# A change to a kernel

A Trainium2 kernel in raw Bass. Each change is traced through the code before it is run; then its result is given, and at the end why.

## The inputs

From the reference program:

~~~python
kernel_name = 'mk_xattn_ffn_d2_seqx_r4_d2b562'
~~~

The reference program's inputs, by name, type and shape:

~~~text
x: float32 [16, 128, 256]
ctx_1024: float32 [16, 128, 256]
L0_xattn_Wq: float32 [256, 256]
L0_xattn_Wk: float32 [256, 256]
L0_xattn_Wv: float32 [256, 256]
L0_xattn_Wo: float32 [256, 256]
L0_ffn_ln1_g: float32 [256]
L0_ffn_ln1_b: float32 [256]
L0_ffn_w1: float32 [1024, 256]
L0_ffn_b1: float32 [1024]
L0_ffn_ln2_g: float32 [1024]
L0_ffn_ln2_b: float32 [1024]
L0_ffn_w2: float32 [256, 1024]
L0_ffn_b2: float32 [256]
L1_xattn_ifgate_w: float32 [16, 768]
L1_xattn_ifgate_b: float32 [16]
L1_xattn_outnorm_w: float32 [256]
L1_ffn_weight: float32 [256, 256]
L1_ffn_gate_w: float32 [8, 256]
L1_ffn_lora_U: float32 [8, 16, 256]
L1_ffn_lora_V: float32 [8, 256, 16]
~~~

## The kernel

This version passes the check below. Parts that the changes do not touch are left out, as marked.

~~~python
from contextlib import ExitStack
import concourse.bass as bass
from concourse import mybir
F32 = mybir.dt.float32
BF16 = mybir.dt.bfloat16
ALU = mybir.AluOpType
ACT = mybir.ActivationFunctionType
AX_X = mybir.AxisListType.X
NB, S, D = 16, 128, 256
KC = D // 128
H0, DH0 = 16, 16
H1, DH1 = 8, 32
F = 1024
FC = F // 128
E, R = 8, 16
ER = E * R
NM = D + ER + E
EPS = 1e-5
MAGIC = 12582912.0
PARTS = 3
STACK = 6 * DH0
SHIFT = STACK + H0
LOADED = 6 * 16
STORED = 2 * 16
GP = 2
SETS = 3
NG = NB // GP
SETS_STORED = [len(range(i, NG, SETS)) * STORED for i in range(SETS)]
class Turn:
    def __init__(self, b, slot, used):
        self.b, self.slot, self.used = b, slot, used
def peeled(t, n, unroll, stages):
    return [Turn(b, b % unroll, b // unroll) if 0 <= b < n else None for b in range(t, t - stages, -1)]
def pipeline(eng, n, unroll, stages, turn, head=4, first=0, tail=True):
    for t in range(first, n + stages - 1 if tail else n):
        turn(*peeled(t, n, unroll, stages))
def done(eng, sem, at, count, per=1, extra=0):
    if isinstance(at.b, int) and per * (at.b + count) + extra <= 0:
        return
    eng.wait_ge(sem, (at.b + count) * per + extra)
class Chain:
    def __init__(self, eng, sem, per):
        self.eng, self.sem, self.per = eng, sem, per
    def start(self, at):
        self.base, self.n = at.b * self.per, 0
    def mark(self, ins):
        self.n += 1
        ins.then_inc(self.sem, 1)
        return self.base + self.n
    def link(self, ins):
        self.eng.wait_ge(self.sem, self.mark(ins))
    def end(self):
        assert self.n == self.per, (self.n, self.per)
def build(nc, A):
    ctx = ExitStack()
    with ctx:
        def sb(name, shape, dt=F32):
            return ctx.enter_context(nc.sbuf_tensor(name, shape, dt))
        def sem(name):
            return ctx.enter_context(nc.semaphore(name))
        scr_q = nc.dram_tensor("scr_q", [NG, PARTS, GP, 128, KC * S], BF16, kind="Internal").ap()
        scr_k = nc.dram_tensor("scr_k", [NG, PARTS, GP, 128, KC * S], BF16, kind="Internal").ap()
        X = sb("X", [128, NB, D])
        CTXT = sb("CTXT", [128, KC, NB * S])
        QT = sb("QT", [128, KC, NB * S])
# ... lines 66 to 76 left out
        identf = sb("identf", [128, 128]); identb = sb("identb", [128, 128], BF16)
# ... lines 78 to 101 left out
        PS = ctx.enter_context(nc.psum_tensor("PS", [128, 8, 512], F32))
# ... lines 103 to 125 left out
        def chunks(w):
            return w.rearrange("(c p) n -> p c n", p=128)
# ... lines 128 to 149 left out
        PRET = w1f[:].rearrange("p c n -> p (c n)")[0:2 * H1, :]
        l_c = sem("l_chain"); l_w = sem("l_variance_ready"); l_r = sem("l_rstd_ready"); l_p = sem("l_affine_chain")
        def l_links(b):
            return 5 * min(b, NB - 2) + 7 * max(0, b - (NB - 2))
# ... lines 154 to 179 left out
        vx2 = [sb(f"vx2{i}", [128, H1, 64]) for i in range(2)]
        dT = [lnT[i][:].rearrange("p c t -> p (c t)") for i in range(2)]
        smT = [lnb[i][:].rearrange("p c t -> p (c t)") for i in range(2)]
        yTc = sb("yTc", [128, 512]); yc = [sb(f"yc{i}", [128, H1, DH1 + 1]) for i in range(2)]; den = sb("den", [128, H1, 4])
        hd = [sb(f"hd{i}", [128, D]) for i in range(2)]
        hv = [hd[i][:].rearrange("p (h e) -> p h e", h=H1) for i in range(2)]
        hsq = [sb(f"hsq{i}", [128, D]) for i in range(2)]
        ms = [sb(f"ms{i}", [128, H1]) for i in range(2)]; rr = [sb(f"rr{i}", [128, H1]) for i in range(2)]
        c_ld = [sem(f"c_loaded{i}") for i in range(2)]
        c_z = sem("c_zeroed")
        c_arg = sem("c_log_d_ready"); c_s = sem("c_scores_ready"); c_d = sem("c_d_ready")
        c_sm = sem("c_weights_ready"); c_pv = sem("c_pv_done"); c_yT = sem("c_yT_ready")
        c_t4 = sem("c_y_transposed"); c_ch = sem("c_norm_chain")
        c_ms = sem("c_meansq_ready"); c_sq = sem("c_squares_ready"); c_y = sem("c_y_ready"); c_yg = sem("c_gained_ready")
        c_rr = sem("c_rrms_ready"); c_x = sem("c_x_updated"); c_hd = sem("c_heads_ready")
        nd = sb("nd", [128, D]); xT = [sb(f"xT{i}", [128, KC, S]) for i in range(2)]
        smd = [sb(f"smd{i}", [128, 16]) for i in range(2)]; ginv = sb("ginv", [128, 1])
        eD = sb("eD", [128, E])
        esum = sb("esum", [128, 1])
        gt = sb("gt", [128, ER]); gtT = [sb(f"gtT{i}", [ER, S]) for i in range(2)]; ngm = sb("ngm", [128, 1])
        outb = [rest[i][:, 0:D] for i in range(2)]
        d_c1 = sem("d_ln_chain"); d_w = sem("d_variance_ready"); d_r = sem("d_rstd_ready"); d_p = sem("d_power_ready")
        d_n = sem("d_ln_ready"); d_t = sem("d_ln_transposed"); d_xT = sem("d_xT_ready")
        d_m = sem("d_products_done"); d_mx = sem("d_gate_max_ready"); d_e = sem("d_gate_exp_ready")
        d_c2 = sem("d_gate_chain"); d_g = sem("d_gated_ready"); d_gt = sem("d_gated_transposed")
        d_gT = sem("d_gatedT_ready"); d_l = sem("d_lora_done"); d_o = sem("d_out_ready"); d_b = sem("d_base_added")
        d_st = [sem(f"d_stored{i}") for i in range(2)]
        def gt_bank(b):
            return 5 if b == NB - 5 else 6
        base_bank = NB * [7]
        gate_bank = NB * [7]
        base_bank[NB - 4:] = [3, 7, 5, 2]
        gate_bank[NB - 4:] = [4, 2, 4, 0]
        block = ctx.enter_context(nc.Block())
        @block.sync
        def _(sp):
            def load_group(g):
                rows_g, cols_g = slice(g * GP, (g + 1) * GP), slice(g * GP * S, (g + 1) * GP * S)
                sp.dma_start(X[:, rows_g, :], x_v[:, rows_g, :]).then_inc(p_x[g], 16)
                sp.dma_start(CTXT[:, :, cols_g], ctxT_v[:, :, cols_g]).then_inc(p_c[g], 16)
            def load_weights(part):
                if part == 0:
                    sp.dma_start(rows[:, 0:4 * D], A["rows"][0:4 * D].partition_broadcast(128)).then_inc(s_rows, 16)
                elif part == 1:
                    sp.dma_start(w1f[:], chunks(A["w1T"])).then_inc(s_w12[0], 16)
                elif part == 2:
                    sp.dma_start(w2f[:], chunks(A["w2T"])).then_inc(s_w12[1], 16)
                elif part == 3:
                    sp.dma_start(rows[:, 4 * D:], A["rows"][4 * D:].partition_broadcast(128)).then_inc(s_rows2, 16)
                else:
                    sp.dma_start(wg[:], chunks(A["wg"])).then_inc(s_w, 16)
# ... lines 231 to 268 left out
            load_stacks(Turn(3, 3, 0))
            def turn_a(f, _b, _c):
                if f and not (isinstance(f.b, int) and f.b < 4):
                    load_stacks(f)
                if f and f.b in (2, 5, 6, 8, 9):
                    load_weights((2, 5, 6, 8, 9).index(f.b))
            pipeline(sp, NB, 4, 3, turn_a, head=8)
            sp.wait_ge(c_z, 1)
            def load_c(at):
                done(sp, c_pv, at, -1)
                sp.dma_start(vx2[at.slot % 2][:, :, 0:DH1],
                             A["ctx"][at.b].rearrange("t (h e) -> t h e", h=H1)).then_inc(c_ld[at.slot % 2], 16)
            def store_out(at):
                sp.wait_ge(d_o, at.b + 1)
                sp.dma_start(A["out"][at.b], outb[at.slot % 2]).then_inc(d_st[at.slot % 2], 16)
            def turn_cd(n, _a, _b, _c, _e, d):
                if n:
                    load_c(n)
                if d:
                    store_out(d)
            pipeline(sp, NB, 4, 6, turn_cd)
            for i in range(2):
                sp.wait_ge(d_st[i], 16 * NB // 2)
        @block.gpsimd
        def _(pool):
# ... lines 294 to 399 left out
            for tau in range(2, NB + 8):
# ... lines 401 to 404 left out
                elif tau == 6:
                    residual(Turn(NB - 1, 3, 3))
            def gained(b):
                pool.wait_ge(c_y, b.b + 1)
                done(pool, c_x, b, -1)
                gp.tensor_tensor(hv[b.slot % 2], yc[b.slot % 2][:, :, 0:DH1],
                                 gain.rearrange("p (h e) -> p h e", h=H1), ALU.mult).then_inc(c_yg, 1)
            def row_power(c):
                z = smd[c.slot % 2]
                pool.wait_ge(d_w, c.b + 1)
                done(pool, d_n, c, -1)
                gp.tensor_tensor(z[:, 3:4], z[:, 2:3], mhalf[:, 0:1], ALU.pow).then_inc(d_p, 1)
                pool.wait_ge(d_p, c.b + 1)
                gp.tensor_tensor(z[:, 5:6], z[:, 4:5], z[:, 3:4], ALU.mult).then_inc(d_r, 1)
            def head_power(b):
                pool.wait_ge(c_ms, b.b + 1)
                gp.tensor_tensor(rr[b.slot % 2][:], ms[b.slot % 2][:], mhalf[:], ALU.pow).then_inc(c_rr, 1)
            def turn_cd(_n, _a, b, c, _e, _d):
                if b:
                    gained(b)
                if c:
                    row_power(c)
                if b:
                    head_power(b)
            pipeline(pool, NB, 4, 6, turn_cd, tail=False)
            b13, b14, b15 = [Turn(b, b % 4, b // 4) for b in range(NB - 3, NB)]
            gained(b14)
            row_power(b13)
            gained(b15)
            head_power(b14)
            head_power(b15)
            row_power(b14)
            row_power(b15)
        @block.vector
        def _(dve):
            v = nc.vector
            def take_wait(i=0):
                v.memset(spare[:, i:i + 1], 0.0)
            c1 = Chain(dve, p_st, 2)
# ... lines 444 to 510 left out
                def start(self, at):
                    self.base, self.n, self.per = l_links(at.b), 0, l_links(at.b + 1) - l_links(at.b)
# ... lines 513 to 527 left out
            def update(c):
                dve.wait_ge(a_o, c.b + 1)
                v.tensor_tensor(X[:, c.b, :], PS[:, 7, 256:512], X[:, c.b, :], ALU.add).then_inc(a_x, 1)
# ... lines 531 to 732 left out
            def weights(a, n):
                if n == 0:
                    dve.wait_ge(c_s, a.b + 1)
                    done(dve, c_pv, a, 0)
                dve.wait_ge(c_d, a.b * 2 + n + 1)
                v.scalar_tensor_tensor(out=smT[n].rearrange("p (j t) -> p j t", j=4),
                                       in0=PS[:, 2:6, n * 128:(n + 1) * 128], scalar=SC1,
                                       in1=dT[n].rearrange("p (j t) -> p j t", j=4),
                                       op0=ALU.mult, op1=ALU.mult).then_inc(c_sm, 1)
            def gate_max(d):
                dve.wait_ge(d_m, d.b + 1)
                v.tensor_reduce(ngm[:], PS[:, gate_bank[d.b], D + ER:NM], AX_X, ALU.max, negate=True).then_inc(d_mx, 1)
            def gated(d):
                k2.start(d)
                dve.wait_ge(d_e, d.b + 1)
                d_inv = k2.mark(v.reciprocal(ginv[:], esum[:]))
                done(dve, d_gt, d, 0)
                dve.wait_ge(d_c2, d_inv)
                v.scalar_tensor_tensor(out=gt[:].rearrange("p (e r) -> p e r", e=E),
                                       in0=PS[:, gate_bank[d.b], D:D + ER].rearrange("p (e r) -> p e r", e=E),
                                       scalar=ginv[:], in1=eD[:].unsqueeze(2).to_broadcast([128, E, R]),
                                       op0=ALU.mult, op1=ALU.mult).then_inc(d_g, 1)
                k2.end()
            def heads(c):
                dve.wait_ge(c_yg, c.b + 1)
                dve.wait_ge(c_rr, c.b + 1)
                v.tensor_tensor(hv[c.slot % 2], hv[c.slot % 2],
                                rr[c.slot % 2][:].unsqueeze(2).to_broadcast([128, H1, DH1]), ALU.mult).then_inc(c_hd, 1)
            def new_rows(c):
                dve.wait_ge(c_hd, c.b + 1)
                v.tensor_tensor(X[:, c.b, :], hd[c.slot % 2][:], X[:, c.b, :], ALU.add).then_inc(c_x, 1)
            def finish(d):
                dve.wait_ge(d_l, d.b + 1)
                if d.b >= 2:
                    dve.wait_ge(d_st[d.slot % 2], d.b // 2 * 16)
                v.tensor_tensor(outb[d.slot % 2], PS[:, base_bank[d.b], 0:D], X[:, d.b, :], ALU.add).then_inc(d_o, 1)
            def norms(b, c, between=None):
                if b:
                    cc.start(b)
                    yb_l = yc[b.slot % 2][:, :, DH1]
                    dve.wait_ge(c_y, b.b + 1)
                    done(dve, c_ms, b, 0)
                    b_neg = cc.mark(v.scalar_tensor_tensor(out=den[:, :, 0], in0=yb_l, scalar=-1.0, in1=EM[:, b.b, :],
                                                           op0=ALU.mult, op1=ALU.max))
                if c:
                    k1.start(c)
                    zc = smd[c.slot % 2]
                    dve.wait_ge(c_x, c.b + 1)
                    take_wait()
                    c_bn = k1.mark(v.bn_stats(zc[:, 8:14], X[:, c.b, :]))
                if b:
                    dve.wait_ge(c_ch, b_neg)
                    b_abs = cc.mark(v.tensor_tensor(den[:, :, 1], den[:, :, 0], yb_l, ALU.max))
                if c:
                    dve.wait_ge(d_c1, c_bn)
                    done(dve, d_r, c, -1)
                    take_wait()
                    c_var = k1.mark(v.bn_aggr(zc[:, 0:2], zc[:, 8:14]))
                if b:
                    dve.wait_ge(c_ch, b_abs)
                    b_den = cc.mark(v.tensor_scalar(den[:, :, 2], den[:, :, 1], 5e-5, None, ALU.add))
                if c:
                    dve.wait_ge(d_c1, c_var)
                    v.tensor_scalar(zc[:, 4:5], zc[:, 0:1], -1.0, None, ALU.mult)
                    v.tensor_scalar(zc[:, 2:3], zc[:, 1:2], EPS, None, ALU.add).then_inc(d_w, 1)
                    k1.end()
                if between:
                    finish(between)
                if b:
                    dve.wait_ge(c_ch, b_den)
                    b_floor = cc.mark(v.scalar_tensor_tensor(out=den[:, :, 3], in0=den[:, :, 2], scalar=1e-6, in1=den[:, :, 2],
                                                             op0=ALU.mult, op1=ALU.mult))
                    dve.wait_ge(c_sq, b.b + 1)
                    b_sum = cc.mark(v.tensor_reduce(den[:, :, 0], hsq[b.slot % 2][:].rearrange("p (h e) -> p h e", h=H1),
                                                    AX_X, ALU.add))
                    done(dve, c_rr, b, -1)
                    dve.wait_ge(c_ch, b_sum)
                    v.scalar_tensor_tensor(out=ms[b.slot % 2][:], in0=den[:, :, 0], scalar=1.0 / DH1, in1=den[:, :, 3],
                                           op0=ALU.mult, op1=ALU.add).then_inc(c_ms, 1)
                    cc.end()
            def turn_cd(_n, a, b, c, _e, d):
                if d:
                    gate_max(d)
                    gated(d)
                if a:
                    weights(a, 0)
                    weights(a, 1)
                    if a.b == 0:
                        dve.wait_ge(g_sel, 2)
                        v.tensor_copy(MPARTS[:, 1:4, :], PS[:, 7, 0:3 * S].rearrange("p (g s) -> p g s", g=3)).then_inc(g_MR, 1)
                if c:
                    heads(c)
                if d:
                    finish(d)
                if c:
                    new_rows(c)
                norms(b, c)
            pipeline(dve, NB, 4, 6, turn_cd, tail=False)
            b11, b12, b13, b14, b15 = [Turn(b, b % 4, b // 4) for b in range(NB - 5, NB)]
            weights(b15, 0)
            weights(b15, 1)
            gate_max(b11)
            heads(b13)
            new_rows(b13)
            gated(b11)
            norms(b14, b13)
            gate_max(b12)
            norms(b15, None)
            gated(b12)
            finish(b11)
            heads(b14)
            new_rows(b14)
            gate_max(b13)
            norms(None, b14)
            heads(b15)
            new_rows(b15)
            gated(b13)
            norms(None, b15)
            finish(b12)
            gate_max(b14)
            gated(b14)
            finish(b13)
            gate_max(b15)
            dve.wait_ge(d_e, NB)
            dve.wait_ge(d_gt, NB - 1)
            v.tensor_tensor(gt[:].rearrange("p (e r) -> p e r", e=E),
                            PS[:, gate_bank[NB - 1], D:D + ER].rearrange("p (e r) -> p e r", e=E),
                            eD[:].unsqueeze(2).to_broadcast([128, E, R]), ALU.mult).then_inc(d_g, 1)
            v.reciprocal(ginv[:], esum[:]).then_inc(d_c2, 1)
            dve.wait_ge(d_m, NB + 1)
            dve.wait_ge(d_st[1], (NB - 1) // 2 * 16)
            v.tensor_tensor(outb[1], PS[:, base_bank[NB - 1], 0:D], X[:, NB - 1, :], ALU.add).then_inc(d_b, 1)
            finish(b14)
            dve.wait_ge(d_c2, NB)
            dve.wait_ge(d_b, 1)
            dve.wait_ge(d_l, NB)
            v.scalar_tensor_tensor(out=outb[1], in0=PS[:, 3, 0:D], scalar=ginv[:], in1=outb[1],
                                   op0=ALU.mult, op1=ALU.add).then_inc(d_o, 1)
        @block.scalar
        def _(act):
            s = nc.scalar
            def place_ones(i):
                s.activation(kst[i][STACK:SHIFT, :, :], identf[STACK:SHIFT, STACK:SHIFT].unsqueeze(2).to_broadcast([H0, H0, S]),
                             ACT.Copy)
# ... lines 877 to 879 left out
            def turn_p(_st, f, b):
                def high(n, ready, bank, buf):
                    act.wait_ge(ready, b.b + 1)
                    flat = [buf[b.b % SETS][:, i].rearrange("p j (c t) -> p j c t", c=KC) for i in range(2)]
                    s.activation(flat[0], PS[:, bank + b.slot % 2, :].rearrange("p (c j t) -> p j c t", c=KC, j=GP),
                                 ACT.Copy).then_inc(p_hi, 1)
                    return flat[1]
                def middle(n, mid):
                    act.wait_ge(p_rest, b.b * 2 + n + 1)
                    s.activation(mid, rest[n][:].rearrange("p (j c t) -> p j c t", j=GP, c=KC), ACT.Copy).then_inc(p_mid, 1)
# ... lines 890 to 930 left out
                def exp(hg):
                    act.wait_ge(a_s2, b.b * 4 + hg + 1)
                    done(act, a_pv, b, -1, 4, hg + 1)
                    s.activation(pT[:, hg, :], PS[:, hg % 2, :], ACT.Exp, scale=float(DH0) ** -0.5).then_inc(a_e, 1)
                def values(f):
                    act.wait_ge(a_vm, f.b + 1)
                    done(act, a_pv, f, -1, 4)
                    s.activation(vx[f.slot % 2][:, :, 0:DH0], PS[:, 4, 0:256].rearrange("p (h e) -> p h e", h=H0),
                                 ACT.Copy).then_inc(a_v, 1)
# ... lines 940 to 1044 left out
            s.activation(EM[:].rearrange("p b h -> p (b h)"), Mt[:], ACT.Exp).then_inc(g_act, 1)
            def exp(n, half):
                act.wait_ge(c_arg, n.b * 2 + half + 1)
                done(act, c_sm, n, -1, 2, half + 1)
                if n.b == 0 and half == 0:
                    act.wait_ge(g_A, 1)
                for j in range(4):
                    cols, h = slice(j * 128, (j + 1) * 128), 4 * half + j
                    last = s.activation(dT[half][:, cols], PS[:, half, cols], ACT.Exp, scale=1.0, bias=Atok[:, n.b, h:h + 1])
                last.then_inc(c_d, 1)
            def gate_exp(d):
                act.wait_ge(d_mx, d.b + 1)
                done(act, d_g, d, 0)
                done(act, d_c2, d, 0)
                s.activation(eD[:], PS[:, gate_bank[d.b], D + ER:NM], ACT.Exp, bias=ngm[:], accum_out=esum[:]).then_inc(d_e, 1)
            def head_values(b):
                act.wait_ge(c_t4, b.b + 1)
                done(act, c_yg, b, -1)
                done(act, c_ms, b, -1)
                s.activation(yc[b.slot % 2][:], PS[:, 0, :].rearrange("p (h e) -> p h e", h=H1)[:, :, 0:DH1 + 1],
                             ACT.Copy).then_inc(c_y, 1)
                act.wait_ge(c_y, b.b + 1)
                s.activation(hsq[b.slot % 2][:].rearrange("p (h e) -> p h e", h=H1), yc[b.slot % 2][:, :, 0:DH1],
                             ACT.Square).then_inc(c_sq, 1)
            def row_columns(e):
                act.wait_ge(d_t, e.b + 1)
                done(act, d_m, e, 0)
                s.activation(xT[e.slot % 2][:].rearrange("p c t -> p (c t)"), PS[:, 1, 0:256], ACT.Copy).then_inc(d_xT, 1)
            def gated_columns(d):
                act.wait_ge(d_gt, d.b + 1)
                done(act, d_l, d, -1)
                s.activation(gtT[d.slot % 2][:], PS[:, gt_bank(d.b), 0:128], ACT.Copy).then_inc(d_gT, 1)
            def value_columns(a):
                act.wait_ge(c_pv, a.b + 1)
                done(act, c_t4, a, 0)
                s.activation(yTc[:], PS[:, 6, :], ACT.Copy).then_inc(c_yT, 1)
            def normed_rows(c):
                act.wait_ge(d_r, c.b + 1)
                done(act, d_t, c, 0)
                s.activation(nd[:], X[:, c.b, :], ACT.Identity, scale=smd[c.slot % 2][:, 3:4],
                             bias=smd[c.slot % 2][:, 5:6]).then_inc(d_n, 1)
            def turn_cd(n, a, b, c, e, d):
                if d:
                    gate_exp(d)
                if b:
                    head_values(b)
                if e:
                    row_columns(e)
                if d:
                    gated_columns(d)
                if n:
                    exp(n, 0)
                if a:
                    value_columns(a)
                if n:
                    exp(n, 1)
                if c:
                    normed_rows(c)
            pipeline(act, NB, 4, 6, turn_cd, tail=False)
            b11, b12, b13, b14, b15 = [Turn(b, b % 4, b // 4) for b in range(NB - 5, NB)]
            head_values(b14)
            gate_exp(b11)
            row_columns(b12)
            value_columns(b15)
            gated_columns(b11)
            head_values(b15)
            normed_rows(b13)
            gate_exp(b12)
            row_columns(b13)
            gated_columns(b12)
            gate_exp(b13)
            normed_rows(b14)
            gated_columns(b13)
            row_columns(b14)
            normed_rows(b15)
            gate_exp(b14)
            row_columns(b15)
            gated_columns(b14)
            gate_exp(b15)
            gated_columns(b15)
        @block.tensor
        def _(pe):
# ... lines 1127 to 1280 left out
            def keep_busy(bank, count):
                for _ in range(count):
                    t.matmul(PS[:, bank, :], identb[:], maskb[:].unsqueeze(1).to_broadcast([128, 4, 128]), start=True, stop=True)
# ... lines 1284 to 1351 left out
            pe.wait_ge(g, 6)
            t.transpose(PS[:, 3, 0:128], MT[:], identf[:]).then_inc(g_tp, 1)
            keep_busy(4, 3)
            def place(q, bank, at):
                for k in range(PARTS):
                    last = t.matmul(PS[:, bank, at:at + S], sel[:, k, 4 * q:4 * q + 4].rearrange("p b s h -> p (b s h)"),
                                    part[:, k, :], start=(k == 0), stop=(k == PARTS - 1))
                return last
            pe.wait_ge(g_m, 4)
            place(0, 5, 0).then_inc(g_sel, 1)
            def log_d(n, half):
                if n.b == 0 and half == 0:
                    pe.wait_ge(g_MP, 1)
                if n.b == 4 and half == 0:
                    pe.wait_ge(g_MR, 1)
                done(pe, c_d, n, -1, 2, half + 1)
                if half == 0:
                    done(pe, c_y, n, -1)
                else:
                    done(pe, d_xT, n, -3)
                hs = n.slot * H1 + 4 * half
                bank = PS[:, half, :]
                t.matmul(bank, identb[:], maskb[:].unsqueeze(1).to_broadcast([128, 4, 128]), start=True, stop=False)
                for j in range(4):
                    last = t.matmul(bank[:, j * 128:(j + 1) * 128], rowsel[:, hs + j:hs + j + 1].to_broadcast([128, 128]),
                                    MPARTS[:, n.used, :], start=False, stop=(j == 3))
                last.then_inc(c_arg, 1)
            def back(b):
                pe.wait_ge(c_yT, b.b + 1)
                pe.wait_ge(c_d, min(b.b * 2 + 3, 2 * NB))
                done(pe, c_y, b, 0)
                for i in range(4):
                    last = t.transpose(PS[:, 0, i * 128:(i + 1) * 128], yTc[:, i * 128:(i + 1) * 128], identf[:])
                last.then_inc(c_t4, 1)
            def scores(a):
                done(pe, c_sm, a, 0, 2)
                if a.b == 0:
                    pe.wait_ge(g_pre, 2)
                for c in range(KC):
                    for j in range(4):
                        rows32 = slice(32 * j, 32 * j + 32)
                        last = t.matmul(PS[:, 2 + j, c * 128:(c + 1) * 128], CTXT[rows32, c, a.b * S:(a.b + 1) * S],
                                        QT[rows32, c, a.b * S:(a.b + 1) * S], start=True, stop=True)
                last.then_inc(c_s, 1)
            def turn_rows(e):
                pe.wait_ge(d_n, e.b + 1)
                pe.wait_ge(c_d, min(e.b * 2 + 8, 2 * NB))
                done(pe, d_xT, e, 0)
                for i in range(KC):
                    last = t.transpose(PS[:, 1, i * 128:(i + 1) * 128], nd[:, i * 128:(i + 1) * 128], identf[:])
                last.then_inc(d_t, 1)
            def turn_gated(d):
                pe.wait_ge(d_g, d.b + 1)
                if gt_bank(d.b) == 6:
                    pe.wait_ge(c_yT, min(d.b + 4, NB))
                else:
                    pe.wait_ge(c_sm, 2 * NB)
                t.transpose(PS[:, gt_bank(d.b), 0:128], gt[:], identf[:]).then_inc(d_gt, 1)
            def expert(d, bank=None):
                pe.wait_ge(d_gT, d.b + 1)
                t.matmul(PS[:, base_bank[d.b] if bank is None else bank, 0:D], gtT[d.slot % 2][:], wlv[:], start=bank is not None, stop=True,
                         skip_group_check=True).then_inc(d_l, 1)
            def values(a):
                pe.wait_ge(c_ld[a.slot % 2], 16 * (a.b // 2 + 1))
                pe.wait_ge(c_sm, a.b * 2 + 2)
                for h in range(H1):
                    last = t.matmul(PS[64 * (h % 2):64 * (h % 2) + 64, 6, (h // 2) * 128:(h // 2 + 1) * 128],
                                    vx2[a.slot % 2][:, h, :], smT[h // 4][:, (h % 4) * 128:(h % 4 + 1) * 128],
                                    start=True, stop=True)
                last.then_inc(c_pv, 1)
            def wide(e, bank, cols):
                pe.wait_ge(d_xT, e.b + 1)
                for kc in range(KC):
                    last = t.matmul(PS[:, bank, cols], xT[e.slot % 2][:, kc, :], wd[:, kc, cols], start=(kc == 0), stop=(kc == KC - 1))
                return last
            def wide_all(e):
                done(pe, d_o, e, 0)
                wide(e, 7, slice(0, NM)).then_inc(d_m, 1)
            def turn_cd(n, a, b, _c, e, d):
                if b:
                    back(b)
                if a:
                    scores(a)
                    if a.b == 0:
                        for q in range(1, 4):
                            last = place(q, 7, (q - 1) * S)
                        last.then_inc(g_sel, 1)
                if e:
                    turn_rows(e)
                if d:
                    turn_gated(d)
                if n:
                    log_d(n, 0)
                if d:
                    expert(d)
                if a:
                    values(a)
                if n:
                    log_d(n, 1)
                    if n.b == NB - 1:
                        scores(n)
                if e:
                    wide_all(e)
            pipeline(pe, NB, 4, 6, turn_cd, tail=False)
            b11, b12, b13, b14, b15 = [Turn(b, b % 4, b // 4) for b in range(NB - 5, NB)]
            gates, base = slice(D, NM), slice(0, D)
            back(b14)
            turn_rows(b12)
            values(b15)
            wide(b12, gate_bank[NB - 4], gates).then_inc(d_m, 1)
            turn_gated(b11)
            back(b15)
            expert(b11)
            wide(b12, base_bank[NB - 4], base)
            turn_rows(b13)
            wide(b13, gate_bank[NB - 3], gates).then_inc(d_m, 1)
            turn_gated(b12)
            pe.wait_ge(d_o, NB - 4)
            wide(b13, base_bank[NB - 3], base)
            expert(b12)
            turn_gated(b13)
            pe.wait_ge(c_y, NB)
            keep_busy(0, 2)
            turn_rows(b14)
            expert(b13)
            pe.wait_ge(d_g, NB - 3)
            wide(b14, gate_bank[NB - 2], gates).then_inc(d_m, 1)
            turn_rows(b15)
            pe.wait_ge(d_gT, NB - 4)
            wide(b14, base_bank[NB - 2], base)
            wide(b15, gate_bank[NB - 1], gates).then_inc(d_m, 1)
            turn_gated(b14)
            pe.wait_ge(d_g, NB - 2)
            wide(b15, base_bank[NB - 1], base).then_inc(d_m, 1)
            turn_gated(b15)
            expert(b14)
            pe.wait_ge(d_o, NB - 3)
            expert(b15, 3)
def kernel(**inputs):
    import numpy as np
    import concourse.bacc as bacc
    from concourse.bass_utils import run_bass_kernel_spmd as run
    a = {k: np.asarray(v) for k, v in inputs.items()}
    def t2(w):
        return np.ascontiguousarray(w.T)
    def by_dim(w):
        return w.reshape(D, 2, 8, DH0).transpose(0, 1, 3, 2).reshape(D, D)
    wv = a["L0_xattn_Wv"].reshape(D, 2, 8, DH0).transpose(0, 2, 1, 3).reshape(D, D)
    wo = a["L0_xattn_Wo"].reshape(2, 8, DH0, D).transpose(1, 0, 2, 3).reshape(D, D)
    lora_u = a["L1_ffn_lora_U"].reshape(ER, D)
    arrays = {
        "x": a["x"], "ctx": a["ctx_1024"], "ctxT": t2(a["ctx_1024"].reshape(NB * S, D)),
        "wqk": np.concatenate([by_dim(a["L0_xattn_Wq"]), by_dim(a["L0_xattn_Wk"])], axis=1),
        "wvo": np.concatenate([wv, wo], axis=1),
        "w1T": t2(a["L0_ffn_w1"]), "w2T": t2(a["L0_ffn_w2"]), "wg": t2(a["L1_xattn_ifgate_w"]),
        "rows": np.concatenate([a["L0_ffn_ln1_g"], a["L0_ffn_ln1_b"], a["L0_ffn_b2"], a["L1_xattn_outnorm_w"],
                                a["L0_ffn_ln2_g"], a["L0_ffn_ln2_b"], a["L0_ffn_b1"], a["L1_xattn_ifgate_b"]]),
        "wd": np.concatenate([t2(a["L1_ffn_weight"]), t2(lora_u), t2(a["L1_ffn_gate_w"])], axis=1),
        "loraV": np.ascontiguousarray(a["L1_ffn_lora_V"].transpose(0, 2, 1)).reshape(ER, D),
    }
    nc = bacc.Bacc("TRN2", target_bir_lowering=False, num_devices=1)
    arrays = {k: np.ascontiguousarray(v) for k, v in arrays.items()}
    aps = {k: nc.dram_tensor("in_" + k, v.shape, mybir.dt.from_np(v.dtype), kind="ExternalInput").ap() for k, v in arrays.items()}
    aps["out"] = nc.dram_tensor("out", [NB, S, D], F32, kind="ExternalOutput").ap()
    build(nc, aps)
    return run(nc, [{"in_" + k: v for k, v in arrays.items()}], core_ids=[0]).results[0]["out"]
~~~

## The check

Each version is built for the chip and then run in the instruction-level simulator with its race detector on. The run must end, and the outputs must be finite and agree with the reference within bounds. A version can fail by a data race, a semaphore race, a deadlock, NaN or inf, wrong values, a read of memory that it has not written, or a refusal by the build. The simulator fills memory that was never written with NaN and refuses most reads of bytes that still belong to an earlier tile.

## Change 1, to the kernel above

~~~diff
--- before.py
+++ after.py
@@ -180,7 +180,7 @@
         vx2 = [sb(f"vx2{i}", [128, H1, 64]) for i in range(2)]
         dT = [lnT[i][:].rearrange("p c t -> p (c t)") for i in range(2)]
         smT = [lnb[i][:].rearrange("p c t -> p (c t)") for i in range(2)]
-        yTc = sb("yTc", [128, 512]); yc = [sb(f"yc{i}", [128, H1, DH1 + 1]) for i in range(2)]; den = sb("den", [128, H1, 4])
+        yc = [sb(f"yc{i}", [128, H1, DH1 + 1]) for i in range(2)]; den = sb("den", [128, H1, 4])
         hd = [sb(f"hd{i}", [128, D]) for i in range(2)]
         hv = [hd[i][:].rearrange("p (h e) -> p h e", h=H1) for i in range(2)]
         hsq = [sb(f"hsq{i}", [128, D]) for i in range(2)]
@@ -188,8 +188,7 @@
         c_ld = [sem(f"c_loaded{i}") for i in range(2)]
         c_z = sem("c_zeroed")
         c_arg = sem("c_log_d_ready"); c_s = sem("c_scores_ready"); c_d = sem("c_d_ready")
-        c_sm = sem("c_weights_ready"); c_pv = sem("c_pv_done"); c_yT = sem("c_yT_ready")
-        c_t4 = sem("c_y_transposed"); c_ch = sem("c_norm_chain")
+        c_sm = sem("c_weights_ready"); c_pv = sem("c_pv_done"); c_ch = sem("c_norm_chain")
         c_ms = sem("c_meansq_ready"); c_sq = sem("c_squares_ready"); c_y = sem("c_y_ready"); c_yg = sem("c_gained_ready")
         c_rr = sem("c_rrms_ready"); c_x = sem("c_x_updated"); c_hd = sem("c_heads_ready")
         nd = sb("nd", [128, D]); xT = [sb(f"xT{i}", [128, KC, S]) for i in range(2)]
@@ -204,12 +203,10 @@
         d_c2 = sem("d_gate_chain"); d_g = sem("d_gated_ready"); d_gt = sem("d_gated_transposed")
         d_gT = sem("d_gatedT_ready"); d_l = sem("d_lora_done"); d_o = sem("d_out_ready"); d_b = sem("d_base_added")
         d_st = [sem(f"d_stored{i}") for i in range(2)]
-        def gt_bank(b):
-            return 5 if b == NB - 5 else 6
         base_bank = NB * [7]
         gate_bank = NB * [7]
-        base_bank[NB - 4:] = [3, 7, 5, 2]
-        gate_bank[NB - 4:] = [4, 2, 4, 0]
+        base_bank[NB - 3:] = [5, 3, 7]
+        gate_bank[NB - 3:] = [4, 2, 0]
         block = ctx.enter_context(nc.Block())
         @block.sync
         def _(sp):
@@ -281,12 +278,12 @@
             def store_out(at):
                 sp.wait_ge(d_o, at.b + 1)
                 sp.dma_start(A["out"][at.b], outb[at.slot % 2]).then_inc(d_st[at.slot % 2], 16)
-            def turn_cd(n, _a, _b, _c, _e, d):
+            def turn_cd(n, _a, _c, _e, d):
                 if n:
                     load_c(n)
                 if d:
                     store_out(d)
-            pipeline(sp, NB, 4, 6, turn_cd)
+            pipeline(sp, NB, 4, 5, turn_cd)
             for i in range(2):
                 sp.wait_ge(d_st[i], 16 * NB // 2)
         @block.gpsimd
@@ -419,21 +416,17 @@
             def head_power(b):
                 pool.wait_ge(c_ms, b.b + 1)
                 gp.tensor_tensor(rr[b.slot % 2][:], ms[b.slot % 2][:], mhalf[:], ALU.pow).then_inc(c_rr, 1)
-            def turn_cd(_n, _a, b, c, _e, _d):
-                if b:
-                    gained(b)
+            def turn_cd(_n, a, c, _e, _d):
                 if c:
                     row_power(c)
-                if b:
-                    head_power(b)
-            pipeline(pool, NB, 4, 6, turn_cd, tail=False)
-            b13, b14, b15 = [Turn(b, b % 4, b // 4) for b in range(NB - 3, NB)]
-            gained(b14)
-            row_power(b13)
+                if a:
+                    gained(a)
+                    head_power(a)
+            pipeline(pool, NB, 4, 5, turn_cd, tail=False)
+            b14, b15 = [Turn(b, b % 4, b // 4) for b in range(NB - 2, NB)]
             gained(b15)
-            head_power(b14)
+            row_power(b14)
             head_power(b15)
-            row_power(b14)
             row_power(b15)
         @block.vector
         def _(dve):
@@ -766,89 +759,78 @@
                 if d.b >= 2:
                     dve.wait_ge(d_st[d.slot % 2], d.b // 2 * 16)
                 v.tensor_tensor(outb[d.slot % 2], PS[:, base_bank[d.b], 0:D], X[:, d.b, :], ALU.add).then_inc(d_o, 1)
-            def norms(b, c, between=None):
-                if b:
-                    cc.start(b)
-                    yb_l = yc[b.slot % 2][:, :, DH1]
-                    dve.wait_ge(c_y, b.b + 1)
-                    done(dve, c_ms, b, 0)
-                    b_neg = cc.mark(v.scalar_tensor_tensor(out=den[:, :, 0], in0=yb_l, scalar=-1.0, in1=EM[:, b.b, :],
-                                                           op0=ALU.mult, op1=ALU.max))
-                if c:
-                    k1.start(c)
-                    zc = smd[c.slot % 2]
-                    dve.wait_ge(c_x, c.b + 1)
-                    take_wait()
-                    c_bn = k1.mark(v.bn_stats(zc[:, 8:14], X[:, c.b, :]))
-                if b:
-                    dve.wait_ge(c_ch, b_neg)
-                    b_abs = cc.mark(v.tensor_tensor(den[:, :, 1], den[:, :, 0], yb_l, ALU.max))
-                if c:
-                    dve.wait_ge(d_c1, c_bn)
-                    done(dve, d_r, c, -1)
-                    take_wait()
-                    c_var = k1.mark(v.bn_aggr(zc[:, 0:2], zc[:, 8:14]))
-                if b:
-                    dve.wait_ge(c_ch, b_abs)
-                    b_den = cc.mark(v.tensor_scalar(den[:, :, 2], den[:, :, 1], 5e-5, None, ALU.add))
-                if c:
-                    dve.wait_ge(d_c1, c_var)
-                    v.tensor_scalar(zc[:, 4:5], zc[:, 0:1], -1.0, None, ALU.mult)
-                    v.tensor_scalar(zc[:, 2:3], zc[:, 1:2], EPS, None, ALU.add).then_inc(d_w, 1)
-                    k1.end()
-                if between:
-                    finish(between)
-                if b:
-                    dve.wait_ge(c_ch, b_den)
-                    b_floor = cc.mark(v.scalar_tensor_tensor(out=den[:, :, 3], in0=den[:, :, 2], scalar=1e-6, in1=den[:, :, 2],
-                                                             op0=ALU.mult, op1=ALU.mult))
-                    dve.wait_ge(c_sq, b.b + 1)
-                    b_sum = cc.mark(v.tensor_reduce(den[:, :, 0], hsq[b.slot % 2][:].rearrange("p (h e) -> p h e", h=H1),
-                                                    AX_X, ALU.add))
-                    done(dve, c_rr, b, -1)
-                    dve.wait_ge(c_ch, b_sum)
-                    v.scalar_tensor_tensor(out=ms[b.slot % 2][:], in0=den[:, :, 0], scalar=1.0 / DH1, in1=den[:, :, 3],
-                                           op0=ALU.mult, op1=ALU.add).then_inc(c_ms, 1)
-                    cc.end()
-            def turn_cd(_n, a, b, c, _e, d):
+            def row_stats(c):
+                k1.start(c)
+                zc = smd[c.slot % 2]
+                dve.wait_ge(c_x, c.b + 1)
+                take_wait()
+                c_bn = k1.mark(v.bn_stats(zc[:, 8:14], X[:, c.b, :]))
+                dve.wait_ge(d_c1, c_bn)
+                done(dve, d_r, c, -1)
+                take_wait()
+                c_var = k1.mark(v.bn_aggr(zc[:, 0:2], zc[:, 8:14]))
+                dve.wait_ge(d_c1, c_var)
+                v.tensor_scalar(zc[:, 4:5], zc[:, 0:1], -1.0, None, ALU.mult)
+                v.tensor_scalar(zc[:, 2:3], zc[:, 1:2], EPS, None, ALU.add).then_inc(d_w, 1)
+                k1.end()
+            def denominators(b):
+                cc.start(b)
+                yb_l = yc[b.slot % 2][:, :, DH1]
+                dve.wait_ge(c_y, b.b + 1)
+                done(dve, c_ms, b, 0)
+                b_neg = cc.mark(v.scalar_tensor_tensor(out=den[:, :, 0], in0=yb_l, scalar=-1.0, in1=EM[:, b.b, :],
+                                                       op0=ALU.mult, op1=ALU.max))
+                dve.wait_ge(c_ch, b_neg)
+                b_abs = cc.mark(v.tensor_tensor(den[:, :, 1], den[:, :, 0], yb_l, ALU.max))
+                dve.wait_ge(c_ch, b_abs)
+                b_den = cc.mark(v.tensor_scalar(den[:, :, 2], den[:, :, 1], 5e-5, None, ALU.add))
+                dve.wait_ge(c_ch, b_den)
+                cc.mark(v.scalar_tensor_tensor(out=den[:, :, 3], in0=den[:, :, 2], scalar=1e-6, in1=den[:, :, 2],
+                                               op0=ALU.mult, op1=ALU.mult))
+            def mean_squares(b):
+                dve.wait_ge(c_sq, b.b + 1)
+                b_sum = cc.mark(v.tensor_reduce(den[:, :, 0], hsq[b.slot % 2][:].rearrange("p (h e) -> p h e", h=H1),
+                                                AX_X, ALU.add))
+                done(dve, c_rr, b, -1)
+                dve.wait_ge(c_ch, b_sum)
+                v.scalar_tensor_tensor(out=ms[b.slot % 2][:], in0=den[:, :, 0], scalar=1.0 / DH1, in1=den[:, :, 3],
+                                       op0=ALU.mult, op1=ALU.add).then_inc(c_ms, 1)
+                cc.end()
+            def turn_cd(n, a, c, _e, d):
                 if d:
                     gate_max(d)
                     gated(d)
+                if c:
+                    heads(c)
+                    new_rows(c)
+                    row_stats(c)
                 if a:
-                    weights(a, 0)
-                    weights(a, 1)
-                    if a.b == 0:
+                    denominators(a)
+                if d:
+                    finish(d)
+                if a:
+                    mean_squares(a)
+                if n:
+                    weights(n, 0)
+                    weights(n, 1)
+                    if n.b == 0:
                         dve.wait_ge(g_sel, 2)
                         v.tensor_copy(MPARTS[:, 1:4, :], PS[:, 7, 0:3 * S].rearrange("p (g s) -> p g s", g=3)).then_inc(g_MR, 1)
-                if c:
-                    heads(c)
-                if d:
-                    finish(d)
-                if c:
-                    new_rows(c)
-                norms(b, c)
-            pipeline(dve, NB, 4, 6, turn_cd, tail=False)
-            b11, b12, b13, b14, b15 = [Turn(b, b % 4, b // 4) for b in range(NB - 5, NB)]
-            weights(b15, 0)
-            weights(b15, 1)
-            gate_max(b11)
-            heads(b13)
-            new_rows(b13)
-            gated(b11)
-            norms(b14, b13)
+            pipeline(dve, NB, 4, 5, turn_cd, tail=False)
+            b12, b13, b14, b15 = [Turn(b, b % 4, b // 4) for b in range(NB - 4, NB)]
             gate_max(b12)
-            norms(b15, None)
             gated(b12)
-            finish(b11)
             heads(b14)
             new_rows(b14)
+            row_stats(b14)
+            denominators(b15)
+            mean_squares(b15)
+            finish(b12)
             gate_max(b13)
-            norms(None, b14)
+            gated(b13)
             heads(b15)
             new_rows(b15)
-            gated(b13)
-            norms(None, b15)
-            finish(b12)
+            row_stats(b15)
             gate_max(b14)
             gated(b14)
             finish(b13)
@@ -866,7 +848,7 @@
             dve.wait_ge(d_c2, NB)
             dve.wait_ge(d_b, 1)
             dve.wait_ge(d_l, NB)
-            v.scalar_tensor_tensor(out=outb[1], in0=PS[:, 3, 0:D], scalar=ginv[:], in1=outb[1],
+            v.scalar_tensor_tensor(out=outb[1], in0=PS[:, 6, 0:D], scalar=ginv[:], in1=outb[1],
                                    op0=ALU.mult, op1=ALU.add).then_inc(d_o, 1)
         @block.scalar
         def _(act):
@@ -1058,10 +1040,10 @@
                 done(act, d_c2, d, 0)
                 s.activation(eD[:], PS[:, gate_bank[d.b], D + ER:NM], ACT.Exp, bias=ngm[:], accum_out=esum[:]).then_inc(d_e, 1)
             def head_values(b):
-                act.wait_ge(c_t4, b.b + 1)
+                act.wait_ge(c_pv, b.b + 1)
                 done(act, c_yg, b, -1)
                 done(act, c_ms, b, -1)
-                s.activation(yc[b.slot % 2][:], PS[:, 0, :].rearrange("p (h e) -> p h e", h=H1)[:, :, 0:DH1 + 1],
+                s.activation(yc[b.slot % 2][:], PS[:, 6, :].rearrange("p (h e) -> p h e", h=H1)[:, :, 0:DH1 + 1],
                              ACT.Copy).then_inc(c_y, 1)
                 act.wait_ge(c_y, b.b + 1)
                 s.activation(hsq[b.slot % 2][:].rearrange("p (h e) -> p h e", h=H1), yc[b.slot % 2][:, :, 0:DH1],
@@ -1073,53 +1055,41 @@
             def gated_columns(d):
                 act.wait_ge(d_gt, d.b + 1)
                 done(act, d_l, d, -1)
-                s.activation(gtT[d.slot % 2][:], PS[:, gt_bank(d.b), 0:128], ACT.Copy).then_inc(d_gT, 1)
-            def value_columns(a):
-                act.wait_ge(c_pv, a.b + 1)
-                done(act, c_t4, a, 0)
-                s.activation(yTc[:], PS[:, 6, :], ACT.Copy).then_inc(c_yT, 1)
+                s.activation(gtT[d.slot % 2][:], PS[:, gate_bank[d.b], D:D + ER], ACT.Copy).then_inc(d_gT, 1)
             def normed_rows(c):
                 act.wait_ge(d_r, c.b + 1)
                 done(act, d_t, c, 0)
                 s.activation(nd[:], X[:, c.b, :], ACT.Identity, scale=smd[c.slot % 2][:, 3:4],
                              bias=smd[c.slot % 2][:, 5:6]).then_inc(d_n, 1)
-            def turn_cd(n, a, b, c, e, d):
+            def turn_cd(n, a, c, e, d):
                 if d:
                     gate_exp(d)
-                if b:
-                    head_values(b)
                 if e:
                     row_columns(e)
+                if n:
+                    exp(n, 0)
                 if d:
                     gated_columns(d)
-                if n:
-                    exp(n, 0)
                 if a:
-                    value_columns(a)
+                    head_values(a)
                 if n:
                     exp(n, 1)
                 if c:
                     normed_rows(c)
-            pipeline(act, NB, 4, 6, turn_cd, tail=False)
-            b11, b12, b13, b14, b15 = [Turn(b, b % 4, b // 4) for b in range(NB - 5, NB)]
-            head_values(b14)
-            gate_exp(b11)
-            row_columns(b12)
-            value_columns(b15)
-            gated_columns(b11)
-            head_values(b15)
-            normed_rows(b13)
+            pipeline(act, NB, 4, 5, turn_cd, tail=False)
+            b12, b13, b14, b15 = [Turn(b, b % 4, b // 4) for b in range(NB - 4, NB)]
             gate_exp(b12)
             row_columns(b13)
+            head_values(b15)
             gated_columns(b12)
             gate_exp(b13)
             normed_rows(b14)
             gated_columns(b13)
             row_columns(b14)
+            gate_exp(b14)
             normed_rows(b15)
-            gate_exp(b14)
+            gated_columns(b14)
             row_columns(b15)
-            gated_columns(b14)
             gate_exp(b15)
             gated_columns(b15)
         @block.tensor
@@ -1365,10 +1335,8 @@
                 if n.b == 4 and half == 0:
                     pe.wait_ge(g_MR, 1)
                 done(pe, c_d, n, -1, 2, half + 1)
-                if half == 0:
-                    done(pe, c_y, n, -1)
-                else:
-                    done(pe, d_xT, n, -3)
+                if half == 1:
+                    done(pe, d_xT, n, -2)
                 hs = n.slot * H1 + 4 * half
                 bank = PS[:, half, :]
                 t.matmul(bank, identb[:], maskb[:].unsqueeze(1).to_broadcast([128, 4, 128]), start=True, stop=False)
@@ -1376,13 +1344,6 @@
                     last = t.matmul(bank[:, j * 128:(j + 1) * 128], rowsel[:, hs + j:hs + j + 1].to_broadcast([128, 128]),
                                     MPARTS[:, n.used, :], start=False, stop=(j == 3))
                 last.then_inc(c_arg, 1)
-            def back(b):
-                pe.wait_ge(c_yT, b.b + 1)
-                pe.wait_ge(c_d, min(b.b * 2 + 3, 2 * NB))
-                done(pe, c_y, b, 0)
-                for i in range(4):
-                    last = t.transpose(PS[:, 0, i * 128:(i + 1) * 128], yTc[:, i * 128:(i + 1) * 128], identf[:])
-                last.then_inc(c_t4, 1)
             def scores(a):
                 done(pe, c_sm, a, 0, 2)
                 if a.b == 0:
@@ -1395,18 +1356,14 @@
                 last.then_inc(c_s, 1)
             def turn_rows(e):
                 pe.wait_ge(d_n, e.b + 1)
-                pe.wait_ge(c_d, min(e.b * 2 + 8, 2 * NB))
+                pe.wait_ge(c_d, min(e.b * 2 + 6, 2 * NB))
                 done(pe, d_xT, e, 0)
                 for i in range(KC):
                     last = t.transpose(PS[:, 1, i * 128:(i + 1) * 128], nd[:, i * 128:(i + 1) * 128], identf[:])
                 last.then_inc(d_t, 1)
             def turn_gated(d):
                 pe.wait_ge(d_g, d.b + 1)
-                if gt_bank(d.b) == 6:
-                    pe.wait_ge(c_yT, min(d.b + 4, NB))
-                else:
-                    pe.wait_ge(c_sm, 2 * NB)
-                t.transpose(PS[:, gt_bank(d.b), 0:128], gt[:], identf[:]).then_inc(d_gt, 1)
+                t.transpose(PS[:, gate_bank[d.b], D:D + ER], gt[:], identf[:]).then_inc(d_gt, 1)
             def expert(d, bank=None):
                 pe.wait_ge(d_gT, d.b + 1)
                 t.matmul(PS[:, base_bank[d.b] if bank is None else bank, 0:D], gtT[d.slot % 2][:], wlv[:], start=bank is not None, stop=True,
@@ -1414,10 +1371,10 @@
             def values(a):
                 pe.wait_ge(c_ld[a.slot % 2], 16 * (a.b // 2 + 1))
                 pe.wait_ge(c_sm, a.b * 2 + 2)
+                done(pe, c_y, a, 0)
                 for h in range(H1):
-                    last = t.matmul(PS[64 * (h % 2):64 * (h % 2) + 64, 6, (h // 2) * 128:(h // 2 + 1) * 128],
-                                    vx2[a.slot % 2][:, h, :], smT[h // 4][:, (h % 4) * 128:(h % 4 + 1) * 128],
-                                    start=True, stop=True)
+                    last = t.matmul(PS[:, 6, 64 * h:64 * h + DH1 + 1], smT[h // 4][:, (h % 4) * 128:(h % 4 + 1) * 128],
+                                    vx2[a.slot % 2][:, h, 0:DH1 + 1], start=True, stop=True)
                 last.then_inc(c_pv, 1)
             def wide(e, bank, cols):
                 pe.wait_ge(d_xT, e.b + 1)
@@ -1426,67 +1383,54 @@
                 return last
             def wide_all(e):
                 done(pe, d_o, e, 0)
+                if e.b == 0:
+                    pe.wait_ge(g_MR, 1)
                 wide(e, 7, slice(0, NM)).then_inc(d_m, 1)
-            def turn_cd(n, a, b, _c, e, d):
-                if b:
-                    back(b)
+            def turn_cd(n, a, _c, e, d):
+                if e:
+                    turn_rows(e)
+                if n:
+                    log_d(n, 0)
                 if a:
-                    scores(a)
-                    if a.b == 0:
+                    values(a)
+                if d:
+                    turn_gated(d)
+                if n:
+                    log_d(n, 1)
+                    if n.b == 0:
                         for q in range(1, 4):
                             last = place(q, 7, (q - 1) * S)
                         last.then_inc(g_sel, 1)
-                if e:
-                    turn_rows(e)
-                if d:
-                    turn_gated(d)
-                if n:
-                    log_d(n, 0)
                 if d:
                     expert(d)
-                if a:
-                    values(a)
                 if n:
-                    log_d(n, 1)
-                    if n.b == NB - 1:
-                        scores(n)
+                    scores(n)
                 if e:
                     wide_all(e)
-            pipeline(pe, NB, 4, 6, turn_cd, tail=False)
-            b11, b12, b13, b14, b15 = [Turn(b, b % 4, b // 4) for b in range(NB - 5, NB)]
+            pipeline(pe, NB, 4, 5, turn_cd, tail=False)
+            b12, b13, b14, b15 = [Turn(b, b % 4, b // 4) for b in range(NB - 4, NB)]
             gates, base = slice(D, NM), slice(0, D)
-            back(b14)
-            turn_rows(b12)
+            turn_rows(b13)
             values(b15)
-            wide(b12, gate_bank[NB - 4], gates).then_inc(d_m, 1)
-            turn_gated(b11)
-            back(b15)
-            expert(b11)
-            wide(b12, base_bank[NB - 4], base)
-            turn_rows(b13)
             wide(b13, gate_bank[NB - 3], gates).then_inc(d_m, 1)
             turn_gated(b12)
-            pe.wait_ge(d_o, NB - 4)
             wide(b13, base_bank[NB - 3], base)
             expert(b12)
+            turn_rows(b14)
+            wide(b14, gate_bank[NB - 2], gates).then_inc(d_m, 1)
             turn_gated(b13)
-            pe.wait_ge(c_y, NB)
-            keep_busy(0, 2)
-            turn_rows(b14)
+            wide(b14, base_bank[NB - 2], base)
             expert(b13)
-            pe.wait_ge(d_g, NB - 3)
-            wide(b14, gate_bank[NB - 2], gates).then_inc(d_m, 1)
+            keep_busy(0, 6)
+            turn_gated(b14)
             turn_rows(b15)
-            pe.wait_ge(d_gT, NB - 4)
-            wide(b14, base_bank[NB - 2], base)
             wide(b15, gate_bank[NB - 1], gates).then_inc(d_m, 1)
-            turn_gated(b14)
-            pe.wait_ge(d_g, NB - 2)
+            pe.wait_ge(d_o, NB - 3)
             wide(b15, base_bank[NB - 1], base).then_inc(d_m, 1)
             turn_gated(b15)
             expert(b14)
-            pe.wait_ge(d_o, NB - 3)
-            expert(b15, 3)
+            pe.wait_ge(c_y, NB)
+            expert(b15, 6)
 def kernel(**inputs):
     import numpy as np
     import concourse.bacc as bacc
~~~

### Trace

1. The hunks in order.
   - Buffers and semaphores: `yTc`, `c_yT` and `c_t4` are removed.
   - Banks: `gt_bank` is removed. `base_bank[13:16]` = 5, 3, 7 and `gate_bank[13:16]` = 4, 2, 0. Blocks 0 to 12 use bank 7 for both.
   - sync: five stages, n=t, a=t-1, c=t-2, e=t-3, d=t-4.
   - gpsimd: `row_power(c)`, then `gained(a)` and `head_power(a)`.
   - vector: `norms` is split into `row_stats`, `denominators` and `mean_squares`. `weights` acts on n. There is a new tail, and the last operation reads bank 6.
   - scalar: `head_values` reads bank 6 after `c_pv`. `gated_columns` reads `PS[:, gate_bank, D:D+ER]`. `value_columns` is gone.
   - tensor: `back` is gone. `values` writes token-major into bank 6. `turn_gated` transposes into `gate_bank`, columns 256:384. The waits in `log_d`, `turn_rows` and `wide_all` change, and the tail is new.

2. Five-stage loads. `load_c(n)` waits `c_pv >= n-1`, so `values(n-2)` has finished with that `vx2` slot. At n=2 this is `c_pv >= 1`. `values(n)` runs at turn n+1, and its load is issued at turn n before the store. This closes.

3. Bank 6. `values(a)` writes columns 64h to 64h+32, the last being 480, inside 512. Its stationary operand is [128,128] and its moving operand is [128,33], giving [128 tokens, 33]. The old route put value e of head h at partition 64(h%2)+e and transposed it to column 64h+e, so the layout matches `head_values`. Can it overwrite a block not yet read? `done(pe, c_y, a, 0)` waits for `head_values(a-1)`. Each matmul is a complete group, so clearing bits between heads loses nothing. The count-column contents of `vx2` are set in left-out lines, as before. This closes.

4. Banks 0 and 1. `log_d(n,0)` waits `c_d >= 2(n-1)+1`, and bank 0 has no other steady-state user. Bank 1 alternates with the row transpose. `turn_rows(e)` waits `c_d >= 2e+6` = 2n, which is `exp(n-1,1)` done. `log_d(n,1)` waits `d_xT >= n-2` = e+1, which is `row_columns(e)` done. For n=3, e=0 the values are 6 and 1. For n=15, e=12 they are 30 and 13. This closes.

5. Scores one turn earlier. `scores(n)` waits `c_sm >= 2n`. `weights(n)` waits `c_pv >= n`, and `values(n-1)` precedes `scores(n)` on the tensor queue. `scores(0)` overwrites bank 5 only after `log_d(0,0)` waited `g_MP`. `place` for q=1..3 now runs before the `g_pre` wait. The earlier readers of bank 7 and the meaning of `g_pre` are left out, so nothing is concluded there. `wide_all(0)` waits `g_MR` before overwriting bank 7. Its reader follows `g_sel >= 2`, reached by 1+1.

6. Is there a cycle inside a middle turn, t=8 (n=8, a=7, c=6, e=5, d=4)?
   - Tensor: rows(5), log(8,0), values(7), gated transpose(4), log(8,1), expert(4), scores(8), wide(5).
   - Vector: max(4), gated(4), heads(6), rows(6), stats(6), denominators(7), finish(4), squares(7), weights(8).
   - Scalar: gate_exp(4), row_columns(5), exp(8,0), gated_columns(4), head_values(7), exp(8,1), normed(6).
   - `denominators(7)` needs `head_values(7)`, which needs values(7) and the gated transpose(4). Those need only earlier vector work.
   - Gpsimd's `gained(7)` needs `c_x >= 7`, from `new_rows(6)`. `head_power(7)` follows `mean_squares(7)`.
   
   No cycle appears.

7. Split chain. `cc` still makes five marks: neg, abs, den, floor, sum. `den[:, :, 0]` is rewritten only after the `b_abs` wait. Waiting for the fifth mark covers the floor too, since the vector queue is strict FIFO. `row_stats` still waits `d_r >= c-1` before reusing the scalars. `rr` and `hd` alternate by parity, and the `c_x` wait protects them. This closes.

8. Bank 7 for d=0. At turn 3, `wide_all(0)` writes `PS[:, 7, 0:392]`: kc=0 with `start=True`, kc=1 accumulating. Columns 0:256 hold the base product, 256:384 the LoRA products, 384:392 the gates. At turn 4, `gated(0)` reads the middle part and increments `d_g`. Then comes
   `t.transpose(PS[:, gate_bank[d.b], D:D + ER], gt[:], identf[:])`,
   with `gate_bank[0]` = 7. Its access ordering is sound: `d_g` covers vector's read, `d_gt` covers scalar's, and vector's `finish` waits for `d_l`. So this is neither a race nor a bank collision.

9. What happens to the written-bits there? `expert(0)` uses `base_bank[0]` = 7, columns 0:256, with `start=bank is not None`, which is False. It must therefore add onto the base product and needs those bits set. The Trainium skill's PSUM page says `first_mm` clears the bits of the entire 2 KiB bank on each written quadrant, not only its own columns. The transpose covers all 128 partitions, so all four quadrants are affected. With that flag, columns 0:256 keep their data but lose their bits. `expert(0)` then overwrites them, and `finish(0)` stores expert + X, without `x @ weight`.

10. Could the fp32 transpose lack the flag? The builder's line is not shown. The rule for an unflagged matmul-type write is to add where the bit is set, and `wide_all` set the bits of columns 256:384. An adding transpose would leave old LoRA products plus `gt` transposed, so `gtT` would be wrong. Repeated transposes into bank 1 columns 0:256 likewise need overwriting to be right, with `log_d` leaving bits set there. The skill's never-accumulates exception concerns 1- and 2-byte elements, while `gt` and `identf` are fp32. Both readings give finite wrong numbers. `skip_group_check=True` on `expert` skips a check and restores no bits.

11. Extent. The earlier code put this transpose in bank 6, or bank 5 for block 11, away from the open base sum. Now d=0..12 share bank 7. In the tail, `turn_gated(12)` and `expert(12)` do the same. Blocks 13 and 14 transpose into banks 4 and 2 while their bases sit in 5 and 3, so those sums survive. Block 15 uses bank 6 with `start=True` and a separate vector addition.

12. Tail ordering. `values(15)` waits `c_sm >= 32`, freeing banks 2 to 5 for the wide products. `turn_rows(13)` waits `c_d >= 32`, so `keep_busy(0, 6)` meets no reader of bank 0. `wide(15, 7)` waits `d_o >= 13`. `row_columns(15)` waits `d_m >= 15`, and that increment is queued after `wide(13, base)`, the last reader of `xT[1]`. `expert(15, 6)` waits `c_y >= 16`. `d_m` ends at 17, matching `NB + 1`. No deadlock or race is found.

13. Weighing. The traced buffer rotations and waits close. The one fault is the gated transpose inside the bank whose base sum `expert` later continues. It occurs on every schedule for thirteen of sixteen blocks, raises no error by itself, and drops a full matrix product from the output. The forecast is finite but wrong values. The remaining doubt is how the simulator treats bits on an fp32 transpose.

Verdict before the run: it gives wrong values (chance of passing: 22 in 100).

### Result

The version deadlocked.

~~~text
DeadlockException: Deadlock detected!
simulate(): machine quiescent with 42 timeline(s) still parked — deadlock:
  core 0 I-2958: parked on SemWait { wait: SyncWait { sync_type: semaphore, id: 238, ant_name: Some("d_products_done"), wait_mode: sem_ge_imm, wait_value: Some(15), wait_reg: None }, receive_overhead_ns: 7 }
  core 0 I-298: parked on SemWait { wait: SyncWait { sync_type: semaphore, id: 246, ant_name: Some("d_out_ready"), wait_mode: sem_ge_imm, wait_value: Some(14), wait_reg: None }, receive_overhead_ns: 0 }
  core 0 I-4329: parked on SemWait { wait: SyncWait { sync_type: semaphore, id: 243, ant_name: Some("d_gated_transposed"), wait_mode: sem_ge_imm, wait_value: Some(14), wait_reg: None }, receive_overhead_ns: 4 }
  core 0 I-7337: parked on SemWait { wait: SyncWait { sync_type: semaphore, id: 237, ant_name: Some("d_xT_ready"), wait_mode: sem_ge_imm, wait_value: Some(15), wait_reg: None }, receive_overhead_ns: 29 }
[cut]
~~~

## Trying a fix

The message shows a cycle in the tail that step 12 missed. The tensor queue is parked on `d_xT_ready` at 15, the wait of `wide(b14, gate_bank[NB - 2], gates)`. Only `row_columns(b14)` brings that count, and the scalar queue has it after `gated_columns(b13)`, which is parked on `d_gated_transposed` at 14. That increment comes from `turn_gated(b13)`, queued behind the parked `wide`. The rest follows: `gate_max(b14)` waits for `d_products_done` at 15, and `store_out` of block 13 waits for `d_out_ready` at 14. Change 1's new tail line `wide(b14, gate_bank[NB - 2], gates)` set this off by standing before `turn_gated(b13)`. A repair must make both queues use one order. Moving the transpose up matches the pair 14/15, where `turn_gated(b14)` already precedes `wide` of block 15. Pair 12/13 also agrees, so no other place needs the swap.

~~~diff
--- before.py
+++ after.py
@@ -1418,6 +1418,6 @@
             expert(b12)
             turn_rows(b14)
+            turn_gated(b13)
             wide(b14, gate_bank[NB - 2], gates).then_inc(d_m, 1)
-            turn_gated(b13)
             wide(b14, base_bank[NB - 2], base)
             expert(b13)
~~~

`turn_gated(b13)` needs `gated(b13)`, which depends on the gates of block 13, `gate_exp(b13)` and `expert(b12)`, all obtainable before `wide` of block 14. Then `gated_columns(b13)` and `row_columns(b14)` run, and the later tail waits all resolve on a recount. Semaphore totals and bank use do not change. The main risk is the fault of step 9, which the deadlock may have hidden: the transpose may clear the bits of the base sum in bank 7. Chance of passing: 50 in 100.

The patched version gave wrong values.

~~~text
output 0 (16, 128, 256): relative error 4.041e-01 (under 2e-2 is asked for); farthest at (0, 125, 125): 2.6144754886627197 for 16.800670623779297
~~~

### A second try, on top of the first

The first try's cause held: the run now ends, so the deadlock is gone, and the wrong values it hid show. Step 9 names this fault. Output 0 has relative error 0.404, with 2.61 for 16.80 in block 0. `wide_all(0)` leaves the base product open in bank 7. `turn_gated(0)` transposes into the same bank, because `gate_bank[0]` is 7, and clears the written-bits of columns 0:256 too. `expert(0)` has `start=False`, so it overwrites the base, and `finish(0)` adds only X. Blocks 0 to 12 share this; blocks 13 to 15 do not. The transpose needs a bank without an open sum. Bank 0 serves once `exp` of block d+4, half 0, has read it, which is `c_d` at 2(d+4)+1 = 2d+9. Bank 6 would need waits around `values` and `head_values`.

~~~diff
--- before.py
+++ after.py
@@ -1056,5 +1056,5 @@
                 act.wait_ge(d_gt, d.b + 1)
                 done(act, d_l, d, -1)
-                s.activation(gtT[d.slot % 2][:], PS[:, gate_bank[d.b], D:D + ER], ACT.Copy).then_inc(d_gT, 1)
+                s.activation(gtT[d.slot % 2][:], PS[:, 0, D:D + ER], ACT.Copy).then_inc(d_gT, 1)
             def normed_rows(c):
                 act.wait_ge(d_r, c.b + 1)
@@ -1364,5 +1364,6 @@
             def turn_gated(d):
                 pe.wait_ge(d_g, d.b + 1)
-                t.transpose(PS[:, gate_bank[d.b], D:D + ER], gt[:], identf[:]).then_inc(d_gt, 1)
+                pe.wait_ge(c_d, min(d.b * 2 + 9, 2 * NB))
+                t.transpose(PS[:, 0, D:D + ER], gt[:], identf[:]).then_inc(d_gt, 1)
             def expert(d, bank=None):
                 pe.wait_ge(d_gT, d.b + 1)
~~~

The base sum keeps its bits until `expert` adds to it. The new wait needs `exp(n, 0)`, which the scalar queue runs before `gated_columns(d)`, and whose `log_d(n, 0)` precedes the transpose, so no cycle forms. `expert(d)` waits for `d_gT` before the next `log_d` or `keep_busy` writes bank 0. In the tail, `wide` of block 15 waits for `row_columns(b15)`, queued after `gated_columns(b14)`. The remaining risk is another hidden fault in left-out lines. Chance of passing: 88 in 100.

The patched version passed the check.

The pass confirms both cures together; the first run had already tested the swap alone. The patched version was not run on a chip. The bank move cures the lost base sum. It adds one wait: the transpose of block d now waits for `exp` of block d+4, half 0, or in the tail for the last `exp`. Blocks 13 and 14 moved to bank 0 without need, since their base sums stood in banks 5 and 3. Nothing else of the change is taken back.

## Why change 1 failed

The code gives the first rule: an engine executes its own waits in program order, so a cycle of waits never clears. The kernel before the change had the same scalar order, and its tensor queue issued `turn_gated(b13)` before `turn_rows(b14)`. A chip would hang too, since the semaphores and queue orders are the program's own; the Trainium skill's page on debugging hangs names unsatisfiable waits as a usual cause. The second rule is the one step 9 took from the PSUM page; `gt_bank` met it by keeping the transpose in bank 6 or 5.

The trace in hindsight. Step 12 went wrong: "No deadlock or race is found." It checked single waits of the tail but never laid the scalar list beside the tensor list. Step 6 did that only for turn 8, and step 13 then said that the waits close. Step 6 also misread one wait: `done(pool, c_x, b, -1)` makes `gained(7)` wait for `c_x` >= 6, from `new_rows(5)`, not for `c_x` >= 7; turn 8 has no cycle either way.

Steps 8, 9 and 11 hold: once the deadlock was gone, the predicted wrong values came, and moving the transpose cured them. Step 10 left open whether the transpose adds or overwrites. The patched version speaks against adding: its transpose goes into bank 0, where `log_d` has set the bits, and the values are right. No printed line shows the flag, but the runs fit a transpose that carries it. Step 13 was wrong to call the gated transpose the one fault: the cycle in the tail was a second one, and a hang precedes any comparison.

To carry over. When a change reorders an unrolled pipeline tail, write the engines' tail lists side by side and check, block by block, that each wait's increment is not queued behind an instruction that needs this engine's later work. A middle turn that closes says nothing about the tail. A fault found on the way stays a fault when another one stops the run first: while a later matmul still has to continue a sum, let no other write with `first_mm` touch the same bank in any quadrant of that sum, whatever its columns.
